# A change to a kernel

A Trainium2 kernel in Tile. Each change is traced through the code before it is run; then its result is given, and at the end why.

## The inputs

From the reference program:

~~~python
kernel_name = 'mk_gnn_preln_d1_gnn_r8_bad59f'
def setup_inputs(seed: int=0):
    np.random.seed(seed)
    _w = jnp.asarray
    def _rec_inputs():
        import jax
        import jax.numpy as jnp
        _gk = jax.random.key(seed)
        x = -0.0003713 + 1 * jax.random.normal(jax.random.fold_in(_gk, 1), (12500, 256), jnp.float32)
        src = jax.random.randint(jax.random.fold_in(_gk, 2), (200000,), 0, 12500, jnp.int32)
        dst = jnp.minimum((12500 * jax.random.uniform(jax.random.fold_in(_gk, 3), (200000,)) ** 2.0).astype(jnp.int32), 99999)
        _o = jnp.argsort(dst, stable=True)
        src = src[_o]
        dst = dst[_o]
        return (x, src, dst)
    x, src, dst = _rec_inputs()
    def _L0_gnn_setup():
        import jax, jax.numpy as jnp
        import numpy as np
        N, HID, HEADS = (6250, 256, 8)
        D = HID // HEADS
        E = 100000
        def _gnn_layer(x, edge_index, Wq, bq, Wk, bk, Wv, bv, Wskip, bskip, gamma, beta):
            n = x.shape[0]
            src, dst = (edge_index[0], edge_index[1])
            q = (x @ Wq + bq).reshape(n, HEADS, D)
            k = (x @ Wk + bk).reshape(n, HEADS, D)
            v = (x @ Wv + bv).reshape(n, HEADS, D)
            logits = jnp.einsum('ehd,ehd->eh', q[dst], k[src]) / jnp.sqrt(jnp.float32(D))
            seg_max = jax.ops.segment_max(logits, dst, num_segments=n)
            expv = jnp.exp(logits - seg_max[dst])
            denom = jax.ops.segment_sum(expv, dst, num_segments=n)
            attn = expv / denom[dst]
            agg = jax.ops.segment_sum(attn[:, :, None] * v[src], dst, num_segments=n)
            out = agg.reshape(n, HID) + (x @ Wskip + bskip)
            h = jax.nn.gelu(out, approximate=False)
            y = x + h
            mu = jnp.mean(y, axis=-1, keepdims=True)
            var = jnp.var(y, axis=-1, keepdims=True)
            return (y - mu) / jnp.sqrt(var + 1e-05) * gamma + beta
        key = jax.random.key(seed)
        ks = jax.random.split(key, 12)
        s = 0.02
        x = jax.random.normal(ks[0], (N, HID), dtype=jnp.float32)
        edge_index = jax.random.randint(ks[1], (2, E), 0, N, dtype=jnp.int64)
        Wq = jax.random.normal(ks[2], (HID, HID), dtype=jnp.float32) * s
        bq = jnp.zeros((HID,), dtype=jnp.float32)
        Wk = jax.random.normal(ks[3], (HID, HID), dtype=jnp.float32) * s
        bk = jnp.zeros((HID,), dtype=jnp.float32)
        Wv = jax.random.normal(ks[4], (HID, HID), dtype=jnp.float32) * s
        bv = jnp.zeros((HID,), dtype=jnp.float32)
        Wskip = jax.random.normal(ks[5], (HID, HID), dtype=jnp.float32) * s
        bskip = jnp.zeros((HID,), dtype=jnp.float32)
        gamma = jnp.ones((HID,), dtype=jnp.float32)
        beta = jnp.zeros((HID,), dtype=jnp.float32)
        return {'x': x, 'edge_index': edge_index, 'Wq': Wq, 'bq': bq, 'Wk': Wk, 'bk': bk, 'Wv': Wv, 'bv': bv, 'Wskip': Wskip, 'bskip': bskip, 'gamma': gamma, 'beta': beta}
    _L0_gnn_all = _L0_gnn_setup()
    _L0_gnn_in = {k: v for k, v in _L0_gnn_all.items() if k in ('Wq', 'bq', 'Wk', 'bk', 'Wv', 'bv', 'Wskip', 'bskip', 'gamma', 'beta')}
    del _L0_gnn_all
    return {'x': x, 'src': src, 'dst': dst, 'L0_gnn_Wq': _L0_gnn_in['Wq'], 'L0_gnn_bq': _L0_gnn_in['bq'], 'L0_gnn_Wk': _L0_gnn_in['Wk'], 'L0_gnn_bk': _L0_gnn_in['bk'], 'L0_gnn_Wv': _L0_gnn_in['Wv'], 'L0_gnn_bv': _L0_gnn_in['bv'], 'L0_gnn_Wskip': _L0_gnn_in['Wskip'], 'L0_gnn_bskip': _L0_gnn_in['bskip'], 'L0_gnn_gamma': _L0_gnn_in['gamma'], 'L0_gnn_beta': _L0_gnn_in['beta']}
~~~

## The kernel

This version passes the check below. Parts that the changes do not touch are left out, as marked.

~~~python
import math
from contextlib import ExitStack
import concourse.bass as bass
import concourse.tile as tile
from concourse import mybir
from concourse._compat import with_exitstack
from concourse.bass import ds
from concourse.masks import make_identity
F32 = mybir.dt.float32
BF16 = mybir.dt.bfloat16
I32 = mybir.dt.int32
AF = mybir.ActivationFunctionType
# ... lines 13 to 15 left out
PSUM = bass.MemoryType.PSUM
DRAM = bass.MemoryType.DRAM
P = 128
HEADS = 8
BIG = 1.0e38
OFF = 1 << 20
EPS = 1e-5
S = 8
K = 3
CH = K * P
WN = 64
NARROW = {0: 0, 2: 32, 1: 64, 3: 96}
WNN = 32
# ... lines 29 to 34 left out
def gnn_kernel(ctx: ExitStack, tc: tile.TileContext, x, src, dst, Wq, bq, Wk, bk, Wv, bv,
               Wskip, bskip, gamma, beta, out):
    nc = tc.nc
    N, HID = x.shape
    E = src.shape[0]
    D = HID // HEADS
    KC = HID // P
    SUMS = HEADS * (D + 1)
    KV = 2 * HID
    NBLK = N // P + 1
    NP = NBLK * P
    NB = next(n for n in (7, 6, 5, 4, 3, 2, 1) if NBLK % n == 0)
    assert HID % P == 0 and NP + P <= OFF and NBLK <= P and N > P
    dram = ctx.enter_context(tc.tile_pool(name="dram", bufs=1, space=DRAM))
# ... lines 49 to 51 left out
    st_tab = dram.tile([NP, 2], F32, name="st_tab")
# ... lines 53 to 64 left out
    def weights(t, w):
        nc.sync.dma_start(t, w.rearrange("(c p) n -> p c n", p=P))
# ... lines 67 to 69 left out
    def pieces(b3, b, scale):
        with tc.tile_pool(name="pcs", bufs=1) as pool:
# ... lines 72 to 93 left out
        ps = psum.tile([P, KC, P], F32, name="ps_t")
# ... lines 95 to 109 left out
    def project():
        last, products = None, []
        def behind(ins, other):
            tc.add_manual_dep(ins.ins, other.ins.name, mybir.DependencyInfo(
# ... lines 114 to 118 left out
        with tc.tile_pool(name="proj_c", bufs=1) as cpool, \
                tc.tile_pool(name="proj", bufs=2) as pool, \
                tc.tile_pool(name="proj_ps", bufs=2, space=PSUM) as psum:
# ... lines 122 to 143 left out
            for g, (b0, n) in enumerate(zip(starts, sizes)):
# ... lines 145 to 161 left out
                for b in range(n):
                    ins = nc.vector.bn_stats(st[:, b, :], xt[:, b, :])
# ... lines 164 to 171 left out
                last = nc.vector.scalar_tensor_tensor(nr[:, :, 0], mv[:, :, 0], -1.0, nr[:, :, 1],
# ... lines 173 to 178 left out
                for b in range(n):
                    hT = transposed(pool, psum, h[:, b, :])
                    ps_kv = psum.tile([P, 2 * HID], F32, name="ps_kv", bufs=4)
                    for c in range(KC):
                        ins = nc.tensor.matmul(ps_kv, hT[:, c, :], w_kv[:, c, :], start=c == 0,
# ... lines 184 to 190 left out
    def queries(q_tab):
        with tc.tile_pool(name="qry", bufs=2) as pool, \
                tc.tile_pool(name="qry_ps", bufs=2, space=PSUM) as psum:
# ... lines 194 to 205 left out
    def finish(pool, psum, n, xt, sums, weights, mr, b_s, o):
# ... lines 207 to 218 left out
            ps = psum.tile([P, HID], F32, name="ps_s")
# ... lines 220 to 225 left out
        rstd = pool.tile([P, n], F32, name="rstd2")
# ... lines 227 to 236 left out
    NST = -(-(LEN + LEN // 128) // (CH - 1))
    SLACK = NST * (CH - 1) - LEN
    NT = NP + P
    NSLOT = (NBLK + S - 1) // 2 * 2
    assert NSLOT <= P
    pl = ctx.enter_context(tc.tile_pool(name="plan", bufs=1))
# ... lines 243 to 245 left out
    slot_row = pl.tile([1, NSLOT // 2, 4], I32, name="slot_row")
# ... lines 247 to 250 left out
    with tc.tile_pool(name="pln", bufs=1) as pool, tc.tile_pool(name="pln_e", bufs=1) as ep, \
            tc.tile_pool(name="pln_ps", bufs=1, space=PSUM) as psum:
# ... lines 253 to 261 left out
    with branch.Else():
# ... lines 263 to 266 left out
        with tc.tile_pool(name="gfin", bufs=2) as pool, \
                tc.tile_pool(name="gfin_c", bufs=1) as cpool, \
                tc.tile_pool(name="gfin_ps", bufs=2, space=PSUM) as psum:
            b_s = cpool.tile([P, HID], F32, name="b_s")
            rows(b_s, bskip)
            for b0 in range(0, NBLK, NB):
                xt = pool.tile([P, NB, HID], F32, name="x_f")
                sums = pool.tile([P, NB, SUMS], F32, name="sums")
                mr = pool.tile([P, NB, 2], F32, name="mr_f")
# ... lines 276 to 298 left out
def load_edges(nc, pool, a, E, C, fill, name):
    t = pool.tile([P, C], I32, name=name)
    full, rest = divmod(E, C)
# ... lines 302 to 313 left out
def make_plan(tc, pool, ep, psum, src, dst, N, LEN, NST, SLACK, NT, dram, ident, flag, idx, d0_row,
              slot_row, e_tab, pen_tab, products):
    nc = tc.nc
    E = src.shape[0]
    STEP = CH - 1
    C = -(-max(E, (S - 1) * LEN + SLACK + STEP * NST + 1) // P)
# ... lines 320 to 346 left out
    last = pool.tile([NST, S], F32, name="last")
# ... lines 348 to 351 left out
    more = pool.tile([NST, S - 1], F32, name="more")
# ... lines 353 to 361 left out
    at = pool.tile([NST, S], F32, name="at_f")
# ... lines 363 to 370 left out
    for t, tab in ((dch, dst_p), (sch, src_p)):
# ... lines 372 to 377 left out
    for s in range(S):
        ps = psum.tile([P, K, NST], F32, name="ps_i")
        for j in range(K):
            ins = nc.tensor.transpose(ps[:, j, :], sf[:, s, j * P:(j + 1) * P],
# ... lines 382 to 394 left out
    turn = pool.tile([NST, S], F32, name="turn")
# ... lines 396 to 402 left out
    line = pool.tile([1, 2, S], F32, name="line")
# ... lines 404 to 410 left out
    for i, w in enumerate((WNN, WN)):
# ... lines 412 to 417 left out
    nc.vector.tensor_scalar(bad[:, 2, :S - 1], more[0:1, :], float(SLACK), None, op0=OP.is_ge)
    F = NST * S
# ... lines 420 to 434 left out
    nc.vector.tensor_scalar(full, done, float(P), None, op0=OP.is_ge)
# ... lines 436 to 443 left out
    one = pool.tile([1, F], F32, name="one", tag="ge_t")
    nc.vector.memset(one, 1.0)
    gvu = ep.tile([1, 3, F], F32, name="gvu", tag="hd")
    nc.vector.tensor_tensor_scan(gvu[:, 0], one, more_b, 0.0, op0=OP.mult, op1=OP.add)
# ... lines 448 to 483 left out
    nc.vector.tensor_scalar(k[:, 5:6], k[:, 3:4], 0.0, float(N - P), op0=OP.max, op1=OP.min)
    nc.vector.scalar_tensor_tensor(k[:, 6:7], k[:, 6:7], float(NT), k[:, 5:6], op0=OP.mult,
                                   op1=OP.add)
    ps = psum.tile([1, 3, P], F32, name="ps_w")
    for i in range(3):
        nc.tensor.transpose(ps[:, i, :], k[:, 5 + i:6 + i], ident)
    M = slot_row.shape[1] * 2
    for i in range(2):
        nc.vector.tensor_copy(slot_row[:, :, 2 * i:2 * i + 2],
                              ps[:, i, :M].rearrange("o (m b) -> o m b", b=2))
    due = pool.tile([1, M], I32, name="due")
    nc.gpsimd.iota(due, pattern=[[1, M // 2], [0, 2]], base=0, channel_multiplier=0)
    nc.vector.tensor_scalar(due, due, FIN_RATE, None, op0=OP.mult)
    nc.vector.tensor_scalar(due, due, 5, None, op0=OP.arith_shift_right)
    late = pool.tile([1, 2, M], F32, name="late")
    nc.vector.tensor_copy(late[:, 0], due)
# ... lines 500 to 502 left out
    slot = pool.tile([NST, CH], F32, name="slot_n")
    nc.gpsimd.iota(slot, pattern=[[1, CH]], base=0, channel_multiplier=0,
                   allow_small_or_imprecise_dtypes=True)
# ... lines 506 to 514 left out
    for i, w in enumerate((WNN, WN)):
# ... lines 516 to 530 left out
    def row(r, make):
        t = pool.tile([NST, S, CH], BF16, name="row5", bufs=2)
        make(t)
        nc.sync.dma_start(e_tab[:, r * S:(r + 1) * S, :], t)
    row(5, lambda t: nc.vector.tensor_tensor(t, dl, turn[:, :, None].to_broadcast([NST, S, CH]),
                                             op=OP.is_equal))
    nc.vector.memset(df[:, :, CH:], 0.0)
    row(2, lambda t: nc.vector.tensor_copy(t, dl))
# ... lines 539 to 547 left out
    row(1, lambda t: nc.vector.tensor_copy(t, dl))
    row(0, lambda t: nc.vector.tensor_tensor(t, real[:, :, :CH], dl, op=OP.subtract))
    ps = psum.tile([2, P], F32, name="ps_w")
# ... lines 551 to 553 left out
    ps1 = psum.tile([1, 2], F32, name="ps_w")
# ... lines 555 to 563 left out
def make_near(tc, near, near_n):
    nc = tc.nc
    wide = S * WN
    with tc.tile_pool(name="near", bufs=1) as pool:
# ... lines 568 to 580 left out
        for out, cols in ((near, wide), (near_n, near_n.shape[1])):
# ... lines 582 to 584 left out
            if cols == wide:
                iota(n, [[0, S], [1, WN]])
                iota(grp, [[1, S], [0, WN]])
                for s, at in NARROW.items():
                    lo = s * WN + at % WN
                    rest = s * WN + (at + WNN) % WN
                    iota(n[:, lo:lo + WNN], [[1, WNN]])
                    nc.vector.memset(n[:, rest:rest + WNN], NOWHERE)
# ... lines 593 to 615 left out
            if cols < wide:
                ends = pool.tile([6 * S, 1], F32, name="near_e")
                nc.vector.tensor_sub(ends, pick[:, 3:4], pick[:, 5:6])
                for a, w in ((0, WNN), (P, WN)):
                    last = slice(a + w - 1, a + 4 * w, w)
                    nc.vector.tensor_scalar(out[:, last], grp[:, last], ends, None, op0=OP.mult)
def walk_streams(tc, N, HID, NST, ident, idx, d0_row, slot_row, near, near_n, e_tab, pen_tab, h_tab,
                 kv_tab, st_tab, table, x, out, w_q, w_s, one_row, b_q3, b_s3, gam, bet, eps):
    nc = tc.nc
    KV = kv_tab.shape[1]
    SUMS = HID + HEADS
    D = HID // HEADS
    SH = S * HEADS
    KC = HID // P
    NT = table.shape[1]
    NPAIR = slot_row.shape[1]
    tab = table.rearrange("s n d -> (s n) d")
    latest = {}
    def keep(ins):
        before = latest.get(ins.ins.engine)
        if before is not None:
            tc.add_manual_dep(ins.ins, before, mybir.DependencyInfo(
                mybir.DependencyClass.NoSync, mybir.DependencyReason.DATA), reason="kept order")
        latest[ins.ins.engine] = ins.ins.name
        return ins
    def loaded(a, most):
        return nc.values_load_multi_w_load_instructions(
            a, engines=[SP], min_val=0, max_val=most,
            skip_runtime_bounds_check_because=IN_RANGE)[1]
# ... lines 645 to 654 stand in the diff
                self.keep(nc.sync.dma_start(self.sums[:, b, :], tab[ds(row, P), :]))
# ... lines 656 to 662 stand in the diff
        def divisors(self):
            self.den = self.pool.tile([P, 2, HEADS], F32, name="den")
            self.keep(nc.vector.tensor_scalar(self.den, self.sums[:, :, :HEADS], 1e-30, None,
                                              op0=OP.max))
            self.keep(nc.vector.reciprocal(self.den, self.den))
        def turn(self):
            ps = self.ps_h()
            for b in range(2):
                for c in range(KC):
                    self.keep(nc.tensor.transpose(ps[:, b, c, :], self.h[:, b, c * P:(c + 1) * P],
                                                  ident))
# ... lines 674 to 680 stand in the diff
                self.den[:, :, :, None].to_broadcast([P, 2, HEADS, D])))
        def shift(self, engine):
            self.keep(engine.tensor_add(self.x, self.x,
                                        bet[:, None, :].to_broadcast([P, 2, HID])))
        def skip(self):
            self.ps = self.ps_o()
            self.keep(nc.tensor.matmul(self.ps, one_row, b_s3, start=True, stop=False,
                                       skip_group_check=True))
            for b in range(2):
                for c in range(KC):
                    self.keep(nc.tensor.matmul(self.ps[:, b, :], self.hT[:, b, c, :], w_s[:, c, :],
                                               start=False, stop=False, skip_group_check=True))
        def add(self):
            for b in range(2):
# ... lines 695 to 702 stand in the diff
            st = self.pool.tile([P, 2, 6], F32, name="st")
            self.mv = self.pool.tile([P, 2, 2], F32, name="mv")
            for b in range(2):
                self.keep(nc.vector.bn_stats(st[:, b, :], self.g[:, b, :]))
            for b in range(2):
                self.keep(nc.vector.bn_aggr(self.mv[:, b, :], st[:, b, :]))
            for b in range(2):
                self.keep(nc.vector.scalar_tensor_tensor(
                    self.g[:, b, :], self.g[:, b, :], self.mv[:, b, 0:1], gam, op0=OP.subtract,
                    op1=OP.mult))
        def root(self):
            self.rstd = self.pool.tile([P, 2], F32, name="rstd")
            self.keep(nc.scalar.activation(self.rstd, self.mv[:, :, 1], AF.Sqrt, bias=eps))
        def scale(self):
# ... lines 717 to 727 stand in the diff
            return es.enter_context(tc.tile_pool(name=name, bufs=bufs, **kw))
        one = pool_of("wk1", 1)
        gath = pool_of("gath", 5)
        early = pool_of("early", 3)
        hold = pool_of("hold", 2)
        hot = pool_of("hot", 2)
        work = pool_of("work", 2)
        fin = pool_of("fin", 2)
        qe_ps = pool_of("qe_ps", 2, space=PSUM)
        hot_ps = pool_of("hot_ps", 2, space=PSUM)
        xt_ps = pool_of("xt_ps", 1, space=PSUM)
        ag_ps = pool_of("ag_ps", 1, space=PSUM)
        ones = one.tile([P, 1], F32, name="ones")
        nc.vector.memset(ones, 1.0)
        low0 = one.tile([SH, 1], F32, name="low0")
        nc.vector.memset(low0, -BIG)
        wden = []
        for i in range(2):
            t = one.tile([P, S, HEADS], F32, name=f"wden{i}")
            nc.vector.memset(t, 1.0)
            wden.append(t)
        def nodes(c):
            return loaded(d0_row[0:1, c * S:(c + 1) * S], N - 1)
        dummy = one.tile([1, 2], F32, name="dummy")
        nc.vector.memset(dummy, 1.0)
        def table_of(function):
            keep(nc.scalar.activation(dummy[:, 1:2], dummy[:, 0:1], function))
# ... lines 755 to 757 left out
        def prefetch(c):
            g = step[c]
            g["et"] = early.tile([6 * S, CH], BF16, name="et")
            keep(nc.sync.dma_start(g["et"], e_tab[c]))
            g["pen"] = early.tile([P, CH + 1], F32, name="pen")
            keep(nc.sync.dma_start(g["pen"], bass.AP(
                tensor=pen_tab.tensor, offset=pen_tab.offset + c * 2 * S * (CH + 1),
                ap=[[CH + 1, 2 * S], [0, HEADS], [1, CH + 1]])))
        def windows(c):
            hw = step[c]["hw"] = hold.tile([P, 3, HID], F32, name="hw")
            for s, node in enumerate(nodes(c)):
                i, at, w = where(s)
                keep(nc.sync.dma_start(hw[at:at + w, i, :], h_tab[ds(node, w), :]))
        def turn_windows(c, part):
            g = step[c]
            tiles = (range(1), range(1, 3))[part]
            ps = hot_ps.tile([P, 2, KC, P], F32, name="ps_hot")[:, :len(tiles)]
            for b, i in enumerate(tiles):
                for k in range(KC):
                    keep(nc.tensor.transpose(ps[:, b, k, :], g["hw"][:, i, k * P:(k + 1) * P],
                                             ident))
            g["hwT"] = hold.tile([P, 2, KC, P], F32, name="hwT", bufs=1)[:, :len(tiles)]
            keep(nc.scalar.copy(g["hwT"], ps))
        def queries(c, part):
# ... lines 782 to 786 left out
            ps = hot_ps.tile([P, 2, HID], F32, name="ps_hot")[:, :n]
            keep(nc.tensor.matmul(ps, one_row, b_q3[:, :n], start=True, stop=False,
                                  skip_group_check=True))
            for b in range(n):
                for k in range(KC):
                    keep(nc.tensor.matmul(ps[:, b, :], g["hwT"][:, b, k, :], w_q[:, k, :],
                                          start=False, stop=k == KC - 1, skip_group_check=True))
            keep(nc.scalar.copy(g["qw"][:, tiles, :], ps))
        def gather(c, j):
            t = gath.tile([P, S, KV], F32, name="kv")
            for s in range(S):
                nc.gpsimd.indirect_dma_start(
                    out=t[:, s, :], out_offset=None, in_=kv_tab[:, :],
                    in_offset=bass.IndirectOffsetOnAxis(ap=idx[:, s, j, c:c + 1], axis=0))
            step[c].setdefault("kv", []).append(t)
        def hot_e(c, i):
            if i == 0:
                step[c]["to_e"] = hot.tile([P, S // 2, CH], F32, name="to_e")
            ps = hot_ps.tile([P, S * WN], F32, name="ps_hot")
            keep(nc.tensor.matmul(ps[:, :CH], near[:, i * P:(i + 1) * P], step[c]["et"],
                                  start=True, stop=True))
            keep(nc.scalar.activation(step[c]["to_e"][:, i, :], ps[:, :CH], AF.Relu, scale=-1.0,
                                      bias=ones))
        def hot_n(c, j):
            n = near_n.shape[1]
            if j == 0:
                step[c]["to_n"] = hot.tile([P, K, n], F32, name="to_n", bufs=1)
            ps = hot_ps.tile([P, S * WN], F32, name="ps_hot")[:, :n]
            keep(nc.tensor.matmul(ps, step[c]["et"][:, j * P:(j + 1) * P], near_n, start=True,
                                  stop=True))
            keep(nc.scalar.activation(step[c]["to_n"][:, j, :], ps, AF.Relu, scale=-1.0,
                                      bias=ones))
        def spread(c, j, half):
            g = step[c]
            ps = qe_ps.tile([P, 2, 2, HID], F32, name="ps_qe")
            for a in range(2):
                for b in range(2):
                    r = slice(b * WN, (b + 1) * WN)
                    keep(nc.tensor.matmul(ps[:, b, a, :],
                                          g["to_e"][r, 2 * half + a, j * P:(j + 1) * P],
                                          g["qw"][r, (half + a) * half, :], start=True, stop=True))
            g["qe", half] = ps
        def times(c, j, half):
            g = step[c]
            if half == 0:
                g["prod"] = work.tile([P, S, HID], F32, name="prod", bufs=1)
            four = slice(4 * half, 4 * half + 4)
            keep(nc.vector.tensor_tensor(
                g["prod"][:, four, :].rearrange("p (a b) d -> p a b d", a=2),
                g["qe", half].rearrange("p b a d -> p a b d"),
                g["kv"][j][:, four, :HID].rearrange("p (a b) d -> p a b d", a=2), op=OP.mult))
        def total(c, j):
            g = step[c]
            if j == 0:
                g["L"] = work.tile([P, K, SH], F32, name="L")
            keep(nc.vector.tensor_reduce(g["L"][:, j, :].rearrange("p (s h) -> p s h", s=S),
                                         g["prod"].rearrange("p s (h d) -> p s h d", h=HEADS),
                                         AX.X, OP.add))
        def turn(c, j):
            g = step[c]
            if j == 0:
                g["xt"] = xt_ps.tile([P, 512], F32, name="ps_x")
            keep(nc.tensor.transpose(g["xt"][:SH, j * P:(j + 1) * P], g["L"][:, j, :], ident))
            if j == 0:
                keep(nc.scalar.copy(g["xt"][:SH, 0:1],
                                    low0 if c == 0 else step[c - 1]["M"][:, CH - 1:]))
        def maxima(c):
            g = step[c]
            X, R, pen = g["xt"][:SH, :CH], g["xt"][SH:, :CH], g["pen"]
            M = g["M"] = work.tile([SH, CH], F32, name="M")
            W = g["W"] = work.tile([SH, CH], F32, name="W")
            keep(nc.vector.tensor_tensor_scan(R, pen[:SH, :CH], X, -BIG, op0=OP.add, op1=OP.max))
            keep(nc.vector.tensor_tensor_scan(mirrored(M, 0, CH), mirrored(pen[SH:, :], 1, CH),
                                              mirrored(R, 0, CH), -BIG, op0=OP.add, op1=OP.max))
            keep(nc.vector.tensor_tensor(W, X, M, op=OP.subtract))
            keep(nc.scalar.activation(W, W, AF.Exp))
        def turn_back(c):
            g = step[c]
            g["w"] = g["xt"][:, :K * SH].rearrange("p (k n) -> p k n", k=K)
            for j in range(K):
                keep(nc.tensor.transpose(g["w"][:, j, :], g["W"][:, j * P:(j + 1) * P],
                                         ident[:SH, :SH]))
        def weights(c):
            g = step[c]
            g["vw"] = [work.tile([P, S, SUMS], F32, name="vw", bufs=K) for _ in range(K)]
            keep(nc.scalar.copy(wden[c % 2][0:1], g["kv"][0][0:1, :, HID - HEADS:HID]))
            for j in range(1, K):
                keep(nc.scalar.copy(g["vw"][j][:, :, :HEADS],
                                    g["w"][:, j, :].rearrange("p (s h) -> p s h", s=S)))
        def weigh(c, j):
            g = step[c]
            t = g["vw"][j]
            wj = g["w"][:, j, :].rearrange("p (s h) -> p s h", s=S)
            keep(nc.vector.tensor_tensor(
                t[:, :, HEADS:].rearrange("p s (h d) -> p s h d", h=HEADS),
                wj[:, :, :, None].to_broadcast([P, S, HEADS, D]),
                g["kv"][j][:, :, HID:].rearrange("p s (h d) -> p s h d", h=HEADS), op=OP.mult))
            if j == 0:
                keep(nc.vector.tensor_tensor(t[:, :, :HEADS], wj, wden[c % 2], op=OP.mult))
        def add_up(c, i, tiles=range(K)):
# ... lines 887 to 893 stand in the diff
                for s in streams:
                    _, at, w = where(s)
                    keep(nc.tensor.matmul(ps[at:at + w, :],
                                          g["to_n"][:, j, i * P + at:i * P + at + w],
                                          g["vw"][j][:, s, :], start=j == 0, stop=j == K - 1,
                                          skip_group_check=True))
            if tiles[-1] < K - 1:
                return
            if i == 0:
                g["sums"] = work.tile([P, 3, SUMS], F32, name="sums_w", bufs=1)
                g["nodes"] = nodes(c)
            keep(nc.scalar.copy(g["sums"][:, i, :], ps))
            if c + 1 < NST and i != 1:
                carry(c, i)
            for s in streams:
                _, at, w = where(s)
                keep(nc.sync.dma_start(table[s, ds(g["nodes"][s], w - 1), :],
                                       g["sums"][at:at + w - 1, i, :]))
        def carry(c, i):
            sums, kv = step[c]["sums"], step[c + 1]["kv"][0][0:1, :, HID - HEADS:]
            if i == 0:
                for s, at in NARROW.items():
                    r = at + WNN - 1
                    keep(nc.sync.dma_start(kv[:, s:s + 1, :], sums[r:r + 1, 0:1, :]))
            else:
                for b in range(2):
                    r = b * WN + WN - 1
                    keep(nc.sync.dma_start(kv[:, 4 + b::2, :], sums[r:r + 1, 1:3, :]))
        due = {}
        for m in range(NPAIR):
            due.setdefault(min(NST, FIN_FIRST + m * FIN_RATE // 32), []).append(m)
        assert all(len(ms) == 1 for c, ms in due.items() if c < NST)
        rest = due.get(NST - 1, []) + due.get(NST, [])
        prefetch(0)
        windows(0)
        prefetch(1)
        for j in range(K):
            gather(0, j)
        windows(1)
        prefetch(2)
        nc.vector.memset(step[0]["kv"][0][0:1, :, HID - HEADS:], 0.0)
        for i in range(S // 2):
            hot_e(0, i)
        for c in range(2):
# ... lines 938 to 940 left out
            if c == 0:
                windows(2)
                for half in range(2):
                    spread(0, 0, half)
        for i in range(S // 2):
            hot_e(1, i)
        for j in range(K - 1):
            for half in range(2):
                times(0, j, half)
                spread(0, j + 1, half)
# ... lines 951 to 960 stand in the diff
                                     "p (b d) -> p b d", b=2),
                                 keep)
# ... lines 963 to 977 stand in the diff
            turn(c, K - 1)
            if before:
                before.scale()
                before.store()
            if pair:
                pair.turn()
                pair.divisors()
                pair.skip()
            if c + 2 < NST:
                turn_windows(c + 2, 0)
            maxima(c)
            if pair:
                table_of(AF.Gelu)
                pair.divide()
                pair.shift(nc.vector)
# ... lines 993 to 1000 stand in the diff
                queries(c + 2, 0)
            if pair:
                pair.gelu()
            if c + 2 < NST:
                turn_windows(c + 2, 1)
                hot_e(c + 2, 0)
                queries(c + 2, 1)
                for i in range(1, S // 2):
                    hot_e(c + 2, i)
            weigh(c, 1)
            add_up(c, 0, range(K - 1))
# ... lines 1012 to 1077 stand in the diff
    KV = kv_tab.shape[1]
    D = HID // HEADS
    SUMS = HID + HEADS
    ROW = SUMS + HEADS
    T = 8
    C = -(-E // (P * T)) * T
# ... lines 1084 to 1089 left out
    edge = walk.enter_context(tc.tile_pool(name="edge", bufs=1))
    dst_i = load_edges(nc, edge, dst, E, C, N, "dst_g")
    src_i = load_edges(nc, edge, src, E, C, 0, "src_g")
    with tc.tile_pool(name="zero", bufs=1) as pool:
# ... lines 1094 to 1100 left out
        nc.vector.memset(first0[:, :SUMS], 0.0)
        nc.vector.memset(first0[:, SUMS:], -BIG)
# ... lines 1103 to 1106 left out
    same = edge.tile([P, C], F32, name="same")
    slot = edge.tile([P, C], I32, name="slot")
    label = edge.tile([P, 2], F32, name="label")
    with tc.tile_pool(name="prep", bufs=1) as pool:
# ... lines 1111 to 1126 left out
    for i in range(2):
        pen = edge.tile([P, SC + 1], F32, name=f"pen{i}")
        nc.vector.memset(pen, -BIG)
        PEN.append(pen)
    gath = walk.enter_context(tc.tile_pool(name="gath", bufs=3))
    acc = walk.enter_context(tc.tile_pool(name="acc", bufs=4))
    small = walk.enter_context(tc.tile_pool(name="small", bufs=3))
    loaded = {}
    def gather(c):
        qt = gath.tile([P, T, HID], F32, name="qt")
        kvt = gath.tile([P, T, KV], F32, name="kvt")
        for j in range(T):
            t = c * T + j
            for o, tab, idx in ((qt, q_tab, dst_i), (kvt, kv_tab, src_i)):
                nc.gpsimd.indirect_dma_start(
                    out=o[:, j, :], out_offset=None, in_=tab[:, :],
                    in_offset=bass.IndirectOffsetOnAxis(ap=idx[:, t:t + 1], axis=0))
        loaded[c] = (qt, kvt)
    for c in range(min(2, NCHUNK)):
        gather(c)
    prev_m = prev_a = None
    scatters = []
    for c in range(NCHUNK):
        if c + 2 < NCHUNK:
            gather(c + 2)
        qt, kvt = loaded.pop(c)
        X = small.tile([P, HEADS, T + 1], F32, name="X")
# ... lines 1154 to 1161 left out
        nc.scalar.activation(
            pen[:, :SC].rearrange("p (h t) -> p h t", h=HEADS)[:, :, 1:],
            same[:, None, c * T:(c + 1) * T].to_broadcast([P, HEADS, T]), AF.Copy,
            scale=BIG, bias=-BIG)
        R = small.tile([P, HEADS, T + 1], F32, name="R")
        M = small.tile([P, HEADS, T + 1], F32, name="M")
# ... lines 1168 to 1172 left out
        W = small.tile([P, HEADS, T + 1], F32, name="W")
        nc.vector.tensor_sub(W, X, M)
        nc.scalar.activation(W, W, AF.Exp)
        A = acc.tile([P, T + 1, ROW], F32, name="A")
        if c:
            nc.vector.tensor_mul(heads(A[:, 0, :SUMS]), heads(prev_a[:, T, :SUMS]),
                                 W[:, :, 0:1].to_broadcast([P, HEADS, D + 1]))
        else:
            nc.vector.memset(A[:, 0, :SUMS], 0.0)
        a4 = A[:, 1:, :SUMS].rearrange("p t (h d) -> p t h d", h=HEADS)
# ... lines 1183 to 1187 left out
        nc.scalar.copy(A[:, 1:, SUMS:], M[:, :, 1:].rearrange("p h t -> p t h"))
        for j in range(T):
            t = c * T + j
            nc.vector.scalar_tensor_tensor(A[:, j + 1, :SUMS], A[:, j, :SUMS], same[:, t:t + 1],
                                           A[:, j + 1, :SUMS], op0=OP.mult, op1=OP.add)
            if t < C - 1:
# ... lines 1194 to 1197 left out
                tc.declare_no_dep(s.ins, group="rows", reason="a row of the table is written once")
                tc.add_to_no_dep_group("rows", s.ins)
                scatters.append(s)
        prev_m, prev_a = M, A
    with tc.tile_pool(name="mrg", bufs=1) as pool, \
            tc.tile_pool(name="mrg_ps", bufs=1, space=PSUM) as psum:
        firsts = pool.tile([P, ROW], F32, name="firsts")
        ld = nc.sync.dma_start(firsts, table[NP:, :])
        for s in scatters[-6 * T:]:
            tc.add_manual_dep(ld.ins, s.ins.name,
# ... lines 1208 to 1212 left out
        ps = psum.tile([P, 2, P], F32, name="ps_lab")
# ... lines 1214 to 1223 left out
        for j in range(2):
            mT = psum.tile([P, HEADS, P], F32, name="ps_m")
            for h in range(HEADS):
                nc.tensor.transpose(mT[:, h, :],
                                    part[j][:, SUMS + h:SUMS + h + 1].to_broadcast([P, P]), ident)
# ... lines 1229 to 1233 left out
        scaled = pool.tile([P, 2, SUMS], F32, name="scaled")
        for i in range(2):
            nc.vector.tensor_max(fac[:, i], best[:, i, 0], best[:, i, 1])
            nc.vector.tensor_sub(fac[:, i], part[i][:, SUMS:], fac[:, i])
        nc.scalar.activation(fac, fac, AF.Exp)
        for i in range(2):
            nc.vector.tensor_mul(heads(scaled[:, i]), heads(part[i][:, :SUMS]),
# ... lines 1241 to 1248 left out
        before = pool.tile([P, 2, P], F32, name="before")
# ... lines 1250 to 1257 left out
        for i in range(2):
            ps = psum.tile([P, SUMS], F32, name=f"ps_sum{i}")
            for j in range(2):
                nc.tensor.matmul(ps, eq[:, j, i, :], scaled[:, j], start=j == 0, stop=j == 1)
            row = pool.tile([P, ROW], F32, name=f"row{i}")
            nc.vector.tensor_copy(row[:, :SUMS], ps)
            nc.vector.memset(row[:, SUMS:], 0.0)
            nc.gpsimd.indirect_dma_start(
                out=table[:, :],
                out_offset=bass.IndirectOffsetOnAxis(ap=where_i[:, i:i + 1], axis=0),
                in_=row, in_offset=None, bounds_check=LASTROW, oob_is_err=False)
    walk.close()
def sort_edges(tc, src_i, dst_i, sorted_d, ident, nblk):
    nc = tc.nc
    C = dst_i.shape[1]
    with tc.tile_pool(name="srt", bufs=1) as one, tc.tile_pool(name="srt2", bufs=2) as two, \
            tc.tile_pool(name="srt_ps", bufs=1, space=PSUM) as psum:
        lane = one.tile([P, P], F32, name="lane")
        nc.gpsimd.iota(lane, pattern=[[1, P]], base=0, channel_multiplier=0,
                       allow_small_or_imprecise_dtypes=True)
        step = one.tile([P, P], F32, name="s_step")
        nc.gpsimd.iota(step, pattern=[[1, P]], base=0, channel_multiplier=-1,
                       allow_small_or_imprecise_dtypes=True)
        above = one.tile([P, P], F32, name="above")
        below = one.tile([P, P], F32, name="below")
        nc.vector.tensor_scalar(above, step, 0.0, None, op0=OP.is_gt)
        nc.vector.tensor_scalar(below, step, 0.0, None, op0=OP.is_lt)
        ones = one.tile([P, P], F32, name="ones")
        nc.vector.memset(ones, 1.0)
        part = one.tile([P, C], I32, name="part")
        d = one.tile([P, C], F32, name="s_d")
        lo = one.tile([P, C], F32, name="lo")
        hi = one.tile([P, C], F32, name="hi")
# ... lines 1291 to 1295 left out
        base = one.tile([P, nblk], F32, name="base")
        nc.vector.memset(base, 0.0)
        def one_hot(i):
            col = two.tile([P, 2], F32, name="col")
            nc.vector.tensor_copy(col[:, 0:1], lo[:, ds(i, 1)])
            nc.vector.tensor_copy(col[:, 1:2], hi[:, ds(i, 1)])
# ... lines 1302 to 1305 left out
            ps = psum.tile([P, nblk], F32, name="ps_cnt")
# ... lines 1307 to 1311 left out
        ps_a = psum.tile([P, nblk], F32, name="ps_a")
        ps_b = psum.tile([P, nblk], F32, name="ps_b")
        nc.tensor.matmul(ps_a, above, base, start=True, stop=True)
# ... lines 1315 to 1321 left out
        with tc.For_i(0, C, 1) as i:
# ... lines 1323 to 1325 left out
            ps_t = psum.tile([P, 2, P], F32, name="ps_hl")
# ... lines 1327 to 1339 left out
            at = two.tile([P, 1], I32, name="at")
            nc.vector.tensor_add(at, pos[:, 0:1], pos[:, 1:2])
            nc.vector.tensor_add(base, base, ps)
            pair = two.tile([P, 2], I32, name="pair")
# ... lines 1344 to 1354 left out
def kernel(**inputs):
# ... lines 1356 to 1362 left out
    for name in _INS:
        a = _np.ascontiguousarray(inputs[name])
        arrays[f"in_{name}_dram"] = a
        args.append(nc.dram_tensor(f"in_{name}_dram", a.shape, _mybir.dt.from_np(a.dtype),
                                   kind="ExternalInput").ap())
    args.append(nc.dram_tensor("out_0_dram", inputs['x'].shape, _mybir.dt.float32,
# ... lines 1369 to 1373 left out
~~~

## The check

Each version is built for the chip and then run in the instruction-level simulator with its race detector on. The run must end, and the outputs must be finite and agree with the reference within bounds. A version can fail by a data race, a semaphore race, a deadlock, NaN or inf, wrong values, a read of memory that it has not written, or a refusal by the build. The simulator fills memory that was never written with NaN and refuses most reads of bytes that still belong to an earlier tile. Tile gives a tile its slot at its first write; tiles of one tag take their slots in the order in which the code first writes them, while other ready work may be reordered; a deadlock over slots is found when the kernel is built.

## Change 1, to the kernel above

~~~diff
--- before.py
+++ after.py
@@ -645,10 +645,17 @@
     class Pair:
         def __init__(self, pool, m, ps_h, ps_o, keep):
             self.pool, self.m, self.ps_h, self.ps_o, self.keep = pool, m, ps_h, ps_o, keep
-        def fetch(self):
+        def places(self):
             self.sums = self.pool.tile([P, 2, SUMS], F32, name="sums")
             self.x = self.pool.tile([P, 2, HID], F32, name="x_f")
             self.mr = self.pool.tile([P, 2, 2], F32, name="mr_f")
+            self.h = self.pool.tile([P, 2, HID], F32, name="h", bufs=1)
+            self.o = self.pool.tile([P, 2, HID], F32, name="o")
+            self.g = self.sums.rearrange("p b d -> p (b d)")[:, :2 * HID].rearrange(
+                "p (b d) -> p b d", b=2)
+            self.y = self.o
+        def fetch(self):
+            self.places()
             nodes = loaded(slot_row[0:1, self.m, 0:2], N - P)
             rows = loaded(slot_row[0:1, self.m, 2:4], S * NT - P)
             for b, (node, row) in enumerate(zip(nodes, rows)):
@@ -656,7 +663,6 @@
                 self.keep(nc.sync.dma_start(self.x[:, b, :], x[ds(node, P), :]))
                 self.keep(nc.sync.dma_start(self.mr[:, b, :], st_tab[ds(node, P), :]))
         def norm(self):
-            self.h = self.pool.tile([P, 2, HID], F32, name="h", bufs=1)
             for b in range(2):
                 self.keep(nc.scalar.activation(self.h[:, b, :], self.x[:, b, :], AF.Relu,
                                                scale=self.mr[:, b, 1:2], bias=self.mr[:, b, 0:1]))
@@ -674,7 +680,6 @@
             self.hT = self.pool.tile([P, 2, KC, P], F32, name="hT", bufs=1)
             self.keep(nc.scalar.copy(self.hT, ps))
         def divide(self):
-            self.o = self.pool.tile([P, 2, HID], F32, name="o")
             self.keep(nc.vector.tensor_mul(
                 self.o.rearrange("p b (h d) -> p b h d", h=HEADS),
                 self.sums[:, :, HEADS:].rearrange("p b (h d) -> p b h d", h=HEADS),
@@ -695,8 +700,6 @@
                 self.keep(nc.tensor.matmul(self.ps[:, b, :], ident, self.o[:, b, :], start=False,
                                            stop=True, skip_group_check=True))
         def gelu(self):
-            self.g = self.sums.rearrange("p b d -> p (b d)")[:, :2 * HID].rearrange(
-                "p (b d) -> p b d", b=2)
             self.keep(nc.scalar.activation(self.g, self.ps, AF.Gelu))
         def stats(self):
             self.keep(nc.vector.tensor_add(self.g, self.g, self.h))
@@ -717,11 +720,31 @@
             self.keep(nc.vector.reciprocal(self.rstd, self.rstd))
             for b in range(2):
                 self.keep(nc.vector.scalar_tensor_tensor(
-                    self.o[:, b, :], self.g[:, b, :], self.rstd[:, b:b + 1], self.x[:, b, :],
+                    self.y[:, b, :], self.g[:, b, :], self.rstd[:, b:b + 1], self.x[:, b, :],
                     op0=OP.mult, op1=OP.add))
         def store(self):
             for b, node in enumerate(loaded(slot_row[0:1, self.m, 0:2], N - P)):
-                self.keep(nc.sync.dma_start(out[ds(node, P), :], self.o[:, b, :]))
+                self.keep(nc.sync.dma_start(out[ds(node, P), :], self.y[:, b, :]))
+    class Last(Pair):
+        def __init__(self, pool, m, room, small, ps_h, ps_o, keep):
+            Pair.__init__(self, pool, m, ps_h, ps_o, keep)
+            self.room, self.mr = room, small
+        def places(self):
+            room = self.room
+            self.sums = room[:, :2 * SUMS].rearrange("p (b d) -> p b d", b=2)
+            self.x = room[:, 2 * SUMS:2 * SUMS + 2 * HID].rearrange("p (b d) -> p b d", b=2)
+            self.h = room[:, 2 * SUMS + 2 * HID:2 * SUMS + 4 * HID].rearrange(
+                "p (b d) -> p b d", b=2)
+            self.o = self.g = self.sums[:, :, HEADS:]
+            self.y = self.x
+        def fetch_rows(self):
+            self.places()
+            for b, node in enumerate(loaded(slot_row[0:1, self.m, 0:2], N - P)):
+                self.keep(nc.sync.dma_start(self.x[:, b, :], x[ds(node, P), :]))
+                self.keep(nc.sync.dma_start(self.mr[:, b, :], st_tab[ds(node, P), :]))
+        def fetch_sums(self):
+            for b, row in enumerate(loaded(slot_row[0:1, self.m, 2:4], S * NT - P)):
+                self.keep(nc.sync.dma_start(self.sums[:, b, :], tab[ds(row, P), :]))
     rest = []
     with ExitStack() as es:
         def pool_of(name, bufs, **kw):
@@ -887,7 +910,8 @@
             g = step[c]
             streams = [s for s in range(S) if where(s)[0] == i]
             if tiles[0] == 0:
-                g["ps", i] = (hot_ps.tile([P, 2 * HID], F32, name="ps_hot") if i == 1 else
+                g["ps", i] = (hot_ps.tile([P, 2 * HID], F32, name="ps_hot")
+                              if i == 1 or i == 2 and c == NST - 1 else
                               ag_ps.tile([P, 2 * HID], F32, name="ps_a"))[:, :SUMS]
             ps = g["ps", i]
             for j in tiles:
@@ -951,10 +975,9 @@
             total(0, j)
             turn(0, j)
         pair = before = None
-        for c in range(NST):
-            more = c + 1 < NST
+        for c in range(NST - 1):
             pair_next = None
-            if c in due and c < NST - 1:
+            if c in due:
                 pair_next = Pair(fin, due[c][0],
                                  lambda: hot_ps.tile([P, 2, KC, P], F32, name="ps_hot"),
                                  lambda: ag_ps.tile([P, 2 * HID], F32, name="ps_a").rearrange(
@@ -963,15 +986,13 @@
                 pair_next.fetch()
             if c + 3 < NST:
                 windows(c + 3)
-            if more:
-                gather(c + 1, 0)
-                gather(c + 1, 1)
+            gather(c + 1, 0)
+            gather(c + 1, 1)
             if pair:
                 pair.norm()
             for half in range(2):
                 times(c, K - 1, half)
-                if more:
-                    spread(c + 1, 0, half)
+                spread(c + 1, 0, half)
                 hot_n(c, half)
             total(c, K - 1)
             hot_n(c, 2)
@@ -993,8 +1014,7 @@
             turn_back(c)
             weights(c)
             weigh(c, 0)
-            if more:
-                gather(c + 1, 2)
+            gather(c + 1, 2)
             if pair:
                 pair.add()
             if c + 2 < NST:
@@ -1012,66 +1032,126 @@
             weigh(c, 2)
             if pair:
                 table_of(AF.Sqrt)
-            if more:
-                times(c + 1, 0, 0)
-                spread(c + 1, 1, 0)
-                times(c + 1, 0, 1)
-                spread(c + 1, 1, 1)
-                total(c + 1, 0)
-                add_up(c, 0, range(K - 1, K))
-                if c + 3 < NST:
-                    prefetch(c + 3)
-                turn(c + 1, 0)
-                add_up(c, 1)
-                if pair:
-                    pair.stats()
-                    pair.root()
-                    table_of(AF.Exp)
-                times(c + 1, 1, 0)
-                spread(c + 1, 2, 0)
-                times(c + 1, 1, 1)
-                spread(c + 1, 2, 1)
-                total(c + 1, 1)
-                add_up(c, 2)
-                turn(c + 1, 1)
-            else:
-                add_up(c, 0, range(K - 1, K))
-                for i in (1, 2):
-                    add_up(c, i)
-                if pair:
-                    pair.stats()
-                    pair.root()
+            times(c + 1, 0, 0)
+            spread(c + 1, 1, 0)
+            times(c + 1, 0, 1)
+            spread(c + 1, 1, 1)
+            total(c + 1, 0)
+            add_up(c, 0, range(K - 1, K))
+            if c + 3 < NST:
+                prefetch(c + 3)
+            turn(c + 1, 0)
+            add_up(c, 1)
+            if pair:
+                pair.stats()
+                pair.root()
+                table_of(AF.Exp)
+            times(c + 1, 1, 0)
+            spread(c + 1, 2, 0)
+            times(c + 1, 1, 1)
+            spread(c + 1, 2, 1)
+            total(c + 1, 1)
+            add_up(c, 2)
+            turn(c + 1, 1)
             before, pair = pair, pair_next
             if c > 1:
                 step[c - 2] = None
+        c = NST - 1
+        assert len(rest) <= 6
+        mrs = one.tile([P, 6, 2, 2], F32, name="mr_l")
+        lasts, banks = [], {}
+        def room(i):
+            if i % 2 == 0:
+                room.tile = gath.tile([P, S, KV], F32, name="kv").rearrange("p s d -> p (s d)")
+            half = S * KV // 2
+            return room.tile[:, i % 2 * half:i % 2 * half + half]
+        def bank(i):
+            def get():
+                if i % 2 == 0:
+                    banks[i // 2] = qe_ps.tile([P, 2, 2, HID], F32, name="ps_qe")
+                return banks[i // 2][:, i % 2]
+            return get
+        def last(i):
+            if i < len(rest):
+                lasts.append(Last(fin, rest[i], room(i), mrs[:, i],
+                                  lambda: hot_ps.tile([P, 2, KC, P], F32, name="ps_hot"),
+                                  bank(i), keep))
+                lasts[i].fetch_rows()
+        for i in range(4):
+            last(i)
+        if pair:
+            pair.norm()
+        for half in range(2):
+            times(c, K - 1, half)
+            hot_n(c, half)
+        total(c, K - 1)
+        hot_n(c, 2)
+        turn(c, K - 1)
         if before:
             before.scale()
             before.store()
-    with tc.tile_pool(name="fin2", bufs=3) as pool, \
-            tc.tile_pool(name="fin2_ps", bufs=2, space=PSUM) as psum:
-        pairs = [Pair(pool, m, lambda: psum.tile([P, 2, KC, P], F32, name="ps_t"),
-                      lambda: psum.tile([P, 2, HID], F32, name="ps_s"), lambda ins: ins)
-                 for m in rest]
-        for i in range(len(pairs) + 2):
-            if i < len(pairs):
-                pair = pairs[i]
-                pair.fetch()
-                pair.norm()
-                pair.divisors()
-                pair.divide()
-                pair.shift(nc.gpsimd)
-                pair.turn()
-            if 0 < i <= len(pairs):
-                pair = pairs[i - 1]
-                pair.skip()
-                pair.add()
-                pair.gelu()
-            if i > 1:
-                pair = pairs[i - 2]
-                pair.stats()
-                pair.root()
-                pair.scale()
-                pair.store()
+        for p in lasts[:2]:
+            p.norm()
+        if pair:
+            pair.turn()
+            pair.divisors()
+            pair.skip()
+        maxima(c)
+        if pair:
+            table_of(AF.Gelu)
+            pair.divide()
+            pair.shift(nc.vector)
+        turn_back(c)
+        weights(c)
+        weigh(c, 0)
+        for i in range(4, 6):
+            last(i)
+        if pair:
+            pair.add()
+            pair.gelu()
+        for p in lasts[:2]:
+            p.turn()
+            p.skip()
+        for p in lasts[2:4]:
+            p.norm()
+        weigh(c, 1)
+        for i in range(3):
+            add_up(c, i, range(K - 1))
+        weigh(c, 2)
+        for i in range(3):
+            add_up(c, i, range(K - 1, K))
+        for p in lasts:
+            p.fetch_sums()
+        if pair:
+            pair.stats()
+            pair.root()
+            pair.scale()
+            table_of(AF.Gelu)
+        for p in lasts[2:4]:
+            p.turn()
+            p.skip()
+        for p in lasts[4:]:
+            p.norm()
+        for p in lasts:
+            p.shift(nc.vector)
+        if pair:
+            pair.store()
+        for i, p in enumerate(lasts):
+            if i > 3:
+                p.turn()
+                p.skip()
+            p.divisors()
+            p.divide()
+            p.add()
+            p.gelu()
+        table_of(AF.Sqrt)
+        for i in range(len(lasts) + 1):
+            if i < len(lasts):
+                lasts[i].stats()
+                lasts[i].root()
+            if i:
+                lasts[i - 1].scale()
+                lasts[i - 1].store()
 def walk_partitions(tc, src, dst, N, NP, HID, ident, flag, q_tab, kv_tab, table, dram):
     nc = tc.nc
     E = src.shape[0]
~~~

### Trace

1. Hunks in diff order.
- `Pair.places`: tile calls for `sums`, `x_f`, `mr_f`, `h`, `o` gathered; `g` views `sums`; `y = o`.
- `norm`, `divide`, `gelu` lose their allocations; `scale` and `store` use `y`.
- New `Last`: `sums`, `x`, `h` are cut from a `kv` half; `o = g = sums[:, :, HEADS:]`, `y = x`.
- `add_up`: i=2 at c=NST-1 takes `ps_hot` instead of `ps_a`.
- The loop runs to NST-2; `more` is gone.
- The new tail replaces `fin2`: `mr_l`, up to three `kv` tiles, up to three `ps_qe` tiles (`banks`).

2. Numbers. HID=256, SUMS=264, KV=512, KC=2, NBLK=98, NSLOT=(98+7)//2*2=104, NPAIR=52. FIN_FIRST, FIN_RATE and LEN are left out, so n=len(rest) cannot be computed. `assert len(rest) <= 6` bounds it; the trace covers n≤4 and n=5,6.

3. `places` moves only tile() calls. A slot is given at first write: `h` in `norm`, `o` in `divide`, as before. The loop schedule does not change.

4. Room layout. Half = 8·512/2 = 2048 floats. `sums` is 0..527, `x` 528..1039, `h` 1040..1551, all below 2048. The regions are disjoint and each has a writer before its reader: `x` by `fetch_rows`, `h` by `norm`, `sums` by `fetch_sums`. `mrs[:, i]` is [P,2,2], written in `fetch_rows` before `norm`. The new SBUF is 96 bytes per partition.

5. In-place operations. `divide` writes `sums[:, :, HEADS:]` from the same view, element for element; `den` was taken from columns 0..7 earlier by `divisors`. `gelu` overwrites `o` after `add` read it. `scale` writes x = g·rstd + x, with `shift` (x += bet) before it and after every `norm`: norms 0,1, then 2,3, then 4,5 all precede `for p in lasts: p.shift`. `stats` adds `h` [P,2,256] to the strided `g`; the shapes match.

6. Do `kv` slots suffice (bufs=5)? At the tail kv(c,0..2) are live; the tiles of c-1 were freed by their `weigh`. Rooms for last 0/1 and 2/3 take slots four and five. The room for 4/5 needs kv(c,0). Its readers are `times(c,0,·)`, the `wden` copy in `weights(c)` and `weigh(c,0)`, all ahead of `for i in range(4, 6): last(i)`. None of them waits on a later SP DMA, so the kept SP order closes no cycle.

7. `ps_qe` (bufs=2, [P,2,2,256] fp32 = 4096 B, two banks). The last `spread` tiles are released by `times(c, K-1, half)`. `banks[0]` is first written in `lasts[0].skip`, `banks[1]` in `lasts[2].skip`. `banks[2]` is first written in the final loop at i=4, after `gelu` of 0 and 1, the last readers of `banks[0]`. Those need only earlier work, the `fetch_sums` DMAs on SP included, so the slot frees.

8. Written-bits. `banks[..][:, i % 2]` is [P,2,256] = 2048 B, a whole bank each. The Trainium skill, PSUM — Partial Sum Buffer, states that a first matmul clears the bits of only the bank holding its output. So `lasts[1].skip` with `start=True` leaves the open group of `lasts[0]` alone. No other start=True matmul enters those banks before `add`. `gelu(0)` reads bank 0 on ACT while `add(1)` writes bank 1: different banks.

9. `ps_hot` (bufs=2) in the tail, in write order: hot_n ×3, pair.turn, turn 0, turn 1 (each released by the next ACT copy), then `add_up(c,1,range(2))` and `add_up(c,2,range(2))`. Both stay open, filling both slots, while i=0 holds the single `ps_a`. No `ps_hot` write comes before their copies in the second `add_up` loop; turn 2 follows it. With i=2 in `ps_a`, PE would wait for a copy placed behind it; `i == 2 and c == NST - 1` removes that.

10. `ps_a` (bufs=1): `pair.skip` writes it, `pair.gelu` releases it, before `add_up(c,0,..)` in program order. `gelu` needs `pair.add`, earlier on PE, and `pair.divide`, earlier on DVE. No cycle arises.

11. Split accumulation. `add_up(c,i,range(2))` returns at `tiles[-1] < K - 1`; the second call has `tiles[0]`=2 and reuses `g["ps", i]`. `start=j == 0` fires once per stream on its own partitions `at:at+w`, w=32 or 64, so in separate quadrants given the starts in `NARROW`; `where` is left out. `vw` has bufs=K and all three exist from `weights(c)`. Part one reads vw0 and vw1, after `weigh(c,1)`. `g["sums"]` and `g["nodes"]` are set at i=0 of the second call. `carry` is skipped since c+1=NST.

12. `fin` tags used by `Last`.
- `hT` bufs=1: each `turn` copy waits for the previous `skip`. The order is always turn, skip, turn, skip. On PE the transposes of turn 1 follow skip 0, and they go to `ps_hot`.
- `den` bufs=2: divisors(i), divide(i) in sequence.
- `st`, `mv`, `rstd` bufs=2: stats(i), root(i), scale(i-1). mv(i) reuses the slot of mv(i-2), last read by root(i-2). rstd(i) on ACT needs scale(i-2), earlier on DVE than stats(i). `pair.scale` precedes all of these, and `before.scale` precedes `pair.root`.
- Pair tiles: `before` and `pair` are live together, two slots; `h` of `before` was released by its `stats` in the loop. No new `Pair` is fetched in the tail.

13. Coverage of pairs. The loop fetches `due[c]` for c≤NST-2; `rest` holds due[NST-1] and due[NST]. At the tail, `pair` is the one fetched at NST-2 and gets all of norm, turn, divisors, skip, divide, shift, add, gelu, stats, root, scale, store. `before` gets scale and store. `lasts[i]` indexing holds because appends run in order of i. For n=5, `banks[2][:,0]` alone is used. For n≤4 the slices `lasts[4:]` are empty.

14. DRAM order of `fetch_sums`. It reads `tab[ds(row, P), :]`, a view of `table`, after the last `table[s, ds(...)]` DMA writes in program order. The removed pool boundary is gone, and the Trainium skill, DMA: Bandwidth & Descriptors, states that two DMAs on one queue are not ordered; `keep` adds only NoSync edges. The order must come from Tile's read-after-write tracking on the `table` tile. Both accesses have register offsets into the same tensor, so they overlap as declared, and no `declare_no_dep` appears on them in the printed `walk_streams` lines. The placement after the second `add_up` loop makes the dependency point the right way. How `table` is allocated is left out.

15. Removed waits. The `fin2` pools and their allocation waits go. `x` and `st_tab` were complete long before, and the loop reads them through the same tracked accesses. Writes to `out` may overlap where rows are clamped to N-P; the tracker serializes these writes, since with their register offsets they overlap as declared. `shift` moves from GpSimd to DVE, on SBUF operands starting at partition 0.

16. Registers. `fetch_rows` for four pairs loads 8 SP values and `fetch_sums` loads up to 12. Each pair of values is consumed by the next DMAs in kept order. The Trainium skill does not say how many registers SP has.

17. Weighing. No printed line yields a certain fault: slot cycles close in steps 6, 7, 9, 10 and 12, bits in 8 and 11, data in 4 and 5. The residual risks are a slot deadlock under the strict kept order, the assert on `len(rest)`, and the `table` read. The riskiest new access is `fetch_sums` reading `tab`, closed by its place after `add_up(c, i, range(K - 1, K))` on a tracked tensor. The version is expected to pass.

Verdict before the run: it passes the check (chance of passing: 72 in 100).

### Result

The version passed the check.

## Why change 1 passed

A near version deadlocked:

~~~text
DeadlockException: Deadlock detected!
Tile ps_a_23820 (needed by I-23821, InstMatmult from kernel.py::919) is waiting for a slot of tag 'ps_a' (without tag= or offset=, a tile's tag is its name) of pool 'ag_ps' (bufs=1); all of that tag's slots are held by ps_a_23806.
If the tiles on a line above must be live at the same time, raise bufs= for their tag or give some of them another tag.
  line 1449, in kernel: with _tile.TileContext(nc) as tc:
~~~

From that version to this one:

~~~diff
--- before.py
+++ after.py
@@ -911,5 +911,6 @@
             streams = [s for s in range(S) if where(s)[0] == i]
             if tiles[0] == 0:
-                g["ps", i] = (hot_ps.tile([P, 2 * HID], F32, name="ps_hot") if i == 1 else
+                g["ps", i] = (hot_ps.tile([P, 2 * HID], F32, name="ps_hot")
+                              if i == 1 or i == 2 and c == NST - 1 else
                               ag_ps.tile([P, 2 * HID], F32, name="ps_a"))[:, :SUMS]
             ps = g["ps", i]
~~~

The tail splits all three accumulations: `for i in range(3): add_up(c, i, range(K - 1))`, then `weigh(c, 2)`, then `add_up(c, i, range(K - 1, K))`. Three PSUM tiles are therefore live at once, and `ag_ps` has one slot.

The deciding rule, from the check and the message, is that a tile's first write waits for a free slot of its tag. The code adds that `keep` chains the TensorE matmuls in written order.

In the near version group 2 took `ps_a`. Line 919 of that version is the matmul in `add_up`, so `ps_a_23820` is an `add_up` tile. The repair changes only group 2 of the last step, which makes it that group's tile, and the holder `ps_a_23806` is the `ps_a` tile written just before it, group 0's. That holder is freed only after its `j == K - 1` matmuls and `nc.scalar.copy(g["sums"][:, i, :], ps)`. Those matmuls are kept behind the waiting one, which closes the cycle. The build gives no program, so nothing reaches a chip.

`i == 1 or i == 2 and c == NST - 1` sends groups 1 and 2 to the two `hot_ps` slots, and no other `ps_hot` tile is written before their copies. Inside the loop group 2 still takes `ps_a`, safely, because `add_up(c, 0, range(K - 1, K))` and its copy precede `add_up(c, 2)`. Behaviour on a chip: not run.

The trace in hindsight. The forecast was right. Step 9 decided it and named the cycle that the near version shows; step 17 ranked `fetch_sums` as the riskiest access instead.

Step 3, "moves only tile() calls", is false: the `self.g` view moves too and `self.y` is added, neither an instruction. Step 11, "all three exist from `weights(c)`", holds for the tile() calls only: `weights` writes `vw` 1 and 2, and `vw` 0 is first written in `weigh(c, 0)`.

Steps 2, 11 and 14 rested on left-out lines (`FIN_RATE`, `where`, `table`). Steps 14 and 15 assumed how Tile tracks register-offset DRAM accesses. The pass settles `len(rest) <= 6`, the register doubt, the slot cycles and, in the simulator, the `table` read.

To carry over. When a change splits PSUM accumulations so that several stay open across calls, count the tiles of each tag live at that point against `bufs`. Check that each holder's last matmul and evacuating copy do not stand behind the next tile's first write in a kept engine order.
